# A change to a kernel

A Trainium2 kernel in raw Bass. Each change is traced through the code before it is run; then its result is given, and at the end why.

## The inputs

From the reference program:

~~~python
kernel_name = 'mk_gnn_ffn_d1_gnn_r8_44c12b'
~~~

The reference program's inputs, by name, type and shape:

~~~text
x: float32 [6250, 256]
src: int32 [106250]
dst: int32 [106250]
edge_type_400: int32 [106250]
L0_gnn_rel1: float32 [400, 256]
L0_gnn_W_in1: float32 [256, 256]
L0_gnn_W_out1: float32 [256, 256]
L0_gnn_W_loop1: float32 [256, 256]
L0_gnn_b1: float32 [256]
L0_gnn_rel2: float32 [400, 256]
L0_gnn_W_in2: float32 [256, 256]
L0_gnn_W_out2: float32 [256, 256]
L0_gnn_W_loop2: float32 [256, 256]
L0_gnn_b2: float32 [256]
L0_gnn_res: float32 [1]
L0_gnn_mu_w: float32 [256, 256]
L0_gnn_mu_b: float32 [256]
L0_ffn_Wr: float32 [256, 8]
L0_ffn_br: float32 [8]
L0_ffn_W1: float32 [8, 256, 512]
L0_ffn_b1: float32 [8, 512]
L0_ffn_W2: float32 [8, 512, 256]
L0_ffn_b2: float32 [8, 256]
L0_ffn_gamma: float32 [256]
L0_ffn_beta: float32 [256]
~~~

## The kernel

This version passes the check below. Parts that the changes do not touch are left out, as marked.

~~~python
from contextlib import ExitStack
import concourse.bass as bass
from concourse import mybir
ALU = mybir.AluOpType
ACT = mybir.ActivationFunctionType
F32 = mybir.dt.float32
I32 = mybir.dt.int32
U32 = mybir.dt.uint32
F32R = mybir.dt.float32r
AX_X = mybir.AxisListType.X
ds = bass.ds
P = 128
NODES, DIM = 6250, 256
DC = DIM // P
CHUNK = 2 * P
CHUNKS = -(-NODES // CHUNK)
# ... lines 17 to 20 left out
GROUP = 4
RING = 16
GROUPS_IN_RING = RING // GROUP
TILES_HALF = -(-HALF // (P * RING)) * RING
TILES = 2 * TILES_HALF
GROUPS = TILES // GROUP
STEPS = TILES // RING
WIN = 80
PAIRS = GROUPS // 2
# ... lines 30 to 37 left out
TYPE_ROWS = GROUPS // 2
# ... lines 39 to 49 left out
BUFS = 4
CAPACITY = float(-(-NODES * 5 // (4 * EXPERTS)))
def wait_past(eng, sem, value):
    if not isinstance(value, int) or value > 0:
        eng.wait_ge(sem, value)
def wait_apart(eng, sem, value, passed):
    if not isinstance(value, int) or value > 0:
        eng.wait_ge(sem, value)
        eng.sem_inc(passed, 1)
def over_chunks(eng, *stages, ring=2, deep=None):
    unroll = deep or ring
    def turn(c, step, q):
        for lag, stage in stages:
            if not isinstance(c, int) or 0 <= c - lag < CHUNKS:
# ... lines 64 to 67 left out
    last = max(lag for lag, _ in stages)
    apart = 2 if deep else 1 - -last // ring
# ... lines 70 to 74 left out
    for c in range(CHUNKS // unroll * unroll, CHUNKS + last):
        turn(c, c // unroll, c % unroll)
class Scope:
# ... lines 78 to 82 left out
        self.nc.clear_and_free_semaphores(self.sems)
        self.nc.all_engine_barrier()
    def sb(self, name, shape, dt=F32):
        return self.ctx.enter_context(self.nc.sbuf_tensor(f"{self.name}_{name}", shape, dt))
    def ps(self, name, shape, dt=F32):
        return self.ctx.enter_context(self.nc.psum_tensor(f"{self.name}_{name}", shape, dt))
    def sem(self, name):
        self.sems.append(self.nc.alloc_semaphore(f"{self.name}_{name}"))
        return self.sems[-1]
def parts(c):
    return LAST_PARTS if isinstance(c, int) and c == CHUNKS - 1 else 2
def width(c):
    return P * parts(c)
def rows_of(dram, c, n=2):
    return dram[ds(c * CHUNK, n * P), :].rearrange("(j p) d -> p j d", p=P)
def product(pe, out, a, b, first=True, last=True):
# ... lines 99 to 104 stand in the diff
    with ExitStack() as ctx:
        s = Scope(nc, ctx, "set")
        dst_i = s.sb("dst_i", [P, TILES], I32)
        types_i = s.sb("types_i", [P, 2 * GROUP * P], I32)
        real = s.sb("real", [P, TILES])
        reach = s.sb("reach", [P, 2, PAIRS])
        ends = s.sb("ends", [P, 2])
        spread = s.sb("spread", [P, 2, PAIRS])
        half_at = s.sb("half_at", [P, PAIRS])
        acc_at = s.sb("acc_at", [P, PAIRS])
        span = s.sb("span", [P, PAIRS])
        span_max = s.sb("span_max", [P, 1])
        x_rows = s.sb("x_rows", [P, BUFS, 2, DIM])
        e_rows = s.sb("e_rows", [P, BUFS, 2, DIM])
        stats = s.sb("stats", [P, BUFS, 2, 6])
        mv = s.sb("mv", [P, BUFS, 2, 2])
        rstd = s.sb("rstd", [P, BUFS, 2])
        tr = [s.ps(f"tr{b}", [P, DC, CHUNK]) for b in range(BUFS)]
# ... lines 123 to 146 left out
        passed = s.sem("passed")
        block = ctx.enter_context(nc.Block())
        @block.sync
        def _(sp):
# ... lines 151 to 162 left out
        def _(pool):
# ... lines 164 to 185 left out
        def _(dve):
            def lowest_and_highest(c, *place):
                if isinstance(c, int) and c == 1:
                    dve.wait_ge(tables, 1)
                    dve.scalar_tensor_tensor(real[:], K["dst"][:], float(FAR), K["dst"][:],
                                             ALU.is_lt, ALU.mult).then_inc(chain, 1)
                    dve.tensor_reduce(reach[:, 0], K["dst"][:].rearrange("p (g t) -> p g t", t=2 * GROUP), AX_X,
                                      ALU.min).then_inc(reached, 1)
                    dve.wait_ge(chain, 1)
                    dve.tensor_reduce(reach[:, 1], real[:].rearrange("p (g t) -> p g t", t=2 * GROUP), AX_X,
                                      ALU.max).then_inc(reached, 1)
            def of_all_rows(c, *place):
                if isinstance(c, int) and c == 5:
                    dve.wait_ge(reach_turned, 1)
                    for h, op in enumerate((ALU.min, ALU.max)):
                        dve.tensor_reduce(ends[0:PAIRS, h:h + 1], turned[0:PAIRS, h], AX_X, op).then_inc(ends_done, 1)
                    for h, sign in enumerate((-1.0, 1.0)):
                        dve.wait_ge(ends_done, h + 1)
                        dve.tensor_scalar(spread[0:PAIRS, h], K["ident"][0:PAIRS, 0:PAIRS], ends[0:PAIRS, h:h + 1], sign,
                                          ALU.mult, ALU.mult).then_inc(spread_done, 1)
            def edge_tables(c, *place):
                if not isinstance(c, int) or c != 3:
# ... lines 208 to 210 left out
                dve.tensor_tensor(K["dst_rel"][:].rearrange("p (g t) -> p g t", t=2 * GROUP),
                                  K["dst"][:].rearrange("p (g t) -> p g t", t=2 * GROUP),
                                  minus_gmin.unsqueeze(2).to_broadcast([P, PAIRS, 2 * GROUP]), ALU.add).then_inc(chain, 1)
                dve.tensor_tensor(acc_at[:], half_at[:], minus_gmin, ALU.subtract).then_inc(chain, 1)
# ... lines 215 to 226 left out
                dve.tensor_scalar(K["minus_type"][:], K["type_of"][:], -1.0, None, ALU.mult).then_inc(chain, 1)
                dve.tensor_copy(K["ident_r"][:], K["ident"][:]).then_inc(chain, 1)
            def moments(c, b, n):
# ... lines 230 to 233 left out
                for j in range(2):
                    wait_apart(dve, stats_done, 2 * c + 1 + j, passed)
                    dve.bn_aggr(mv[:, b, j], stats[:, b, j]).then_inc(mv_done, 1)
            def normalize(c, b, n):
# ... lines 238 to 240 left out
                for j in range(2):
                    ins = dve.tensor_scalar(e_rows[:, b, j], x_rows[:, b, j], mv[:, b, j, 0:1],
                                            rstd[:, b, j:j + 1], ALU.subtract, ALU.mult)
# ... lines 244 to 248 left out
        def _(pe):
            pe.wait_ge(consts, 9)
            def transpose(c, b, n):
                pe.wait_ge(emb_done, c + 1)
                wait_past(pe, copied, c + 1 - BUFS)
                for k in range(DC):
                    for j in range(2):
                        ins = pe.transpose(tr[b][:, k, j * P:(j + 1) * P],
                                           e_rows[:, b, j, k * P:(k + 1) * P], K["ident"][:])
                ins.then_inc(tr_done, 1)
            def turn_reach(c, *place):
                if isinstance(c, int) and c == 2:
# ... lines 261 to 264 left out
            def widen_ends(c, *place):
                if isinstance(c, int) and c == 2:
# ... lines 267 to 273 left out
        def _(act):
# ... lines 275 to 279 left out
            act.copy(K["dst"][:], dst_i[:]).then_inc(tables, 1)
            act.wait_ge(types_in, 16)
            act.copy(K["typ"][0:TYPE_ROWS], types_i[0:TYPE_ROWS]).then_inc(tables, 1)
            act.wait_ge(consts, 9)
            def copy(c, b, n):
                act.wait_ge(tr_done, c + 1)
                act.copy(columns(K, ds(c, 1)).rearrange("p o k n -> p (o k) n"), tr[b][:]).then_inc(copied, 1)
            def clear(c, b, n):
                act.copy(K["acc"][:, ds(c * CHUNK, CHUNK), :], K["zeros"][:]).then_inc(zeroed, 1)
                act.copy(K["deg"][:, ds(c * CHUNK, CHUNK)],
                         K["zeros"][:].rearrange("p n k -> p (n k)")[:, 0:CHUNK]).then_inc(zeroed, 1)
            over_chunks(act, (0, copy), (0, clear), ring=BUFS)
def over_groups(eng, *stages, rolled=False):
    def turn(i, q):
        for lag, stage in stages:
            step = i + (q - lag) // GROUPS_IN_RING
            g = GROUPS_IN_RING * i + q - lag
            if not isinstance(g, int) or 0 <= g < GROUPS:
                stage(g, (q - lag) % GROUPS_IN_RING, step)
    apart = 2 if rolled else STEPS
    for i in range(apart):
        for q in range(GROUPS_IN_RING):
            turn(i, q)
    if rolled:
        with eng.Fori(apart, STEPS) as i:
            for q in range(GROUPS_IN_RING):
                turn(i, q)
    for t in range(max(lag for lag, _ in stages)):
        turn(STEPS + t // GROUPS_IN_RING, t % GROUPS_IN_RING)
def phase_edges(nc, K, layer, nodes, rel, nodes_t, matrices):
    first = layer == 0
    with ExitStack() as ctx:
        s = Scope(nc, ctx, f"edge{layer}")
        rel_hi = s.sb("rel_hi", [P, RCHUNKS, DIM], F32R)
        rel_lo = s.sb("rel_lo", [P, FULL, DIM], F32R)
        pick = s.sb("pick", [P, P], F32R)
        hot = s.sb("hot", [P, 2, RCHUNKS, GROUP * P], F32R)
        w_raw = K["work"][:].rearrange("p a b f -> p (a b f)")
        xg = [w_raw.rearrange("p (t d) -> p t d", d=DIM), s.sb("xg", [P, RING // 2, DIM])[:]]
        rel_sb = xg[1][:, RING // 2 - RCHUNKS:, :]
        m_hi = s.sb("m_hi", [P, 2, GROUP, DIM + 2], F32R)
        m_lo = s.sb("m_lo", [P, 2, GROUP, DIM], F32R)
        sel = s.sb("sel", [P, GROUPS_IN_RING, GROUP * WIN + P - WIN], F32R)
        sums_sb = s.sb("sums_sb", [WIN, 2, DIM + 2])
        shifted = s.sb("shifted", [P, GROUP])
        win_base = s.sb("win_base", [P, 1])
        rg = [s.ps(f"rg{b}", [P, GROUP, DIM]) for b in range(2)]
        typ = [s.ps(f"typ{b}", [P, GROUP * P]) for b in range(2)]
# ... lines 328 to 333 stand in the diff
        rel_in = s.sem("rel_in")
# ... lines 335 to 340 stand in the diff
        hot_act = s.sem("hot_act")
        rel_done = s.sem("rel_done")
        rel_tile = s.sem("rel_tile")
        messages = s.sem("messages")
        hi_done = s.sem("hi_done")
        lo_done = s.sem("lo_done")
        filled = s.sem("filled")
        summed = s.sem("summed")
        sums_copied = s.sem("sums_copied")
        turned = s.sem("turned")
        added = s.sem("added")
        win_step = s.sem("win_step")
        win_selected = s.sem("win_selected")
        win_summed = s.sem("win_summed")
        win_added = s.sem("win_added")
        passed = s.sem("passed")
        matrices_in = s.sem("matrices_in")
        if first:
# ... lines 359 to 362 left out
        def _(sp):
# ... lines 364 to 368 left out
            if first:
                sp.wait_ge(rel_in, 48)
                for at in range(0, CHUNKS, 5):
                    chunks = slice(at, at + 5)
                    sp.dma_start(nodes_t[chunks].rearrange("c p f -> p c f"),
                                 columns(K, chunks).rearrange("p c k n -> p c (k n)")).then_inc(columns_out, 16)
            sp.wait_ge(messages, GROUPS - 2)
            for k, matrix in enumerate(matrices):
                sp.dma_start(w_raw[:, k * DC * DIM:(k + 1) * DC * DIM].rearrange("p (c m) -> p c m", c=DC),
                             matrix.rearrange("(c p) m -> p c m", p=P)).then_inc(matrices_in, 16)
            sp.wait_ge(matrices_in, 16 * len(matrices))
            if first:
                sp.wait_ge(columns_out, 16 * CHUNKS // 5)
        @block.gpsimd
        def _(pool):
            def gather(g, q, i):
                if isinstance(g, int) and g == GROUPS_IN_RING - 1:
                    pool.wait_ge(rel_split, 3)
                for t in range(GROUP):
                    if t < GROUP - 1:
                        wait_past(pool, rel_tile, (GROUP - 1) * (g - 2) + t + 1)
                    else:
# ... lines 391 to 403 stand in the diff
                    act.activation(hot[:, q % 2, c], typ[q % 2][:], ACT.Abs,
                                   bias=K["minus_type"][:, c:c + 1]).then_inc(distances, 1)
            def one_hot(g, q, i):
                for c in range(HOT_ACT):
                    act.wait_ge(distances, HOT_ACT * g + c + 1)
                    ins = act.activation(hot[:, q % 2, c], hot[:, q % 2, c].bitcast(F32), ACT.Relu,
                                         bias=1.0, scale=-1.0)
                ins.then_inc(hot_act, 1)
            def copy_sums(g, q, i):
                if q % 2 == 1:
                    act.wait_ge(summed, g // 2 + 1)
                    act.copy(sums_sb[:, q // 2], sums[q // 2][0:WIN, :]).then_inc(sums_copied, 1)
            def clear(c):
                if c == 0:
                    act.wait_ge(columns_out, 16 * CHUNKS // 5)
                act.copy(K["acc"][:, ds(ACC_W + c * CHUNK, CHUNK), :], K["zeros"][:]).then_inc(cleared, 1)
            def clear_one(g, q, i):
                if first and CLEAR_AT <= g < CLEAR_AT + CHUNKS:
                    clear(g - CLEAR_AT)
            def later(stage):
                def run(g, q, i):
                    if not isinstance(g, int) or g > 0:
# ... lines 426 to 430 left out
            with act.If(widest >= WIN):
                if first:
                    for c in range(CHUNKS):
                        clear(c)
                over_groups(act, (0, later(distance)), (2, high), (0, later(one_hot)), rolled=True)
            with act.Else():
                over_groups(act, (0, later(distance)), (2, high), (0, later(one_hot)), (3, copy_sums), (0, clear_one))
        @block.vector
        def _(dve):
            dve.memset(rel_sb[:, FULL, :], 0.0).then_inc(rel_zero, 1)
            dve.memset(sel[:].bitcast(F32), 0.0).then_inc(filled, 1)
            def one_hot(g, q, i):
                dve.wait_ge(distances, HOT_ACT * (g + 1))
                for c in range(HOT_ACT, RCHUNKS):
                    ins = dve.tensor_scalar(hot[:, q % 2, c], typ[q % 2][:], K["type_of"][:, c:c + 1], None,
                                            ALU.is_equal)
                ins.then_inc(hot_done, 1)
# ... lines 448 to 462 stand in the diff
            def add(b, base, acc_at):
                part = K["acc"][:, ds(acc_at, WIN), :]
                ins = dve.tensor_tensor(part, part, sums_t[b][:, 0:DC, :].rearrange("p k n -> p n k"), ALU.add)
                if first:
                    part = K["deg"][:, ds(base, WIN)]
                    ins = dve.tensor_tensor(part, part, sums_t[b][:, DC, :], ALU.add)
                return ins
            def short():
                def one_window(g, q, i):
                    select(sel_at(q, 0, GROUP * WIN).rearrange("p (t n) -> p t n", n=WIN),
                           K["dst_rel"][:, ds(GROUP * g, GROUP)])
                def add_window(g, q, i):
                    if q % 2 == 0:
                        return
                    p = g // 2
                    half_at = 0 if p < PAIRS // 2 else ACC_W
                    acc_at = dve.value_load(K["acc_at"][0:1, p:p + 1], min_val=half_at, max_val=half_at + ACC_W - WIN)
                    dve.wait_ge(turned, p + 1)
                    wait_past(dve, added, p)
# ... lines 482 to 488 stand in the diff
                    dve.wait_ge(cleared, CHUNKS)
                def pick_row(g, q, i):
                    if q % 2 == 0:
                        wait_past(dve, typ_done, g)
                        wait_past(dve, picked, 2 * i + q // 2)
                        dve.tensor_copy(pick[0:TYPE_ROWS], K["ident"][0:TYPE_ROWS, ds(2 * i + q // 2, 1)]
                                        .to_broadcast([TYPE_ROWS, P])).then_inc(picked, 1)
                def all_windows(g, q, i):
                    half_at = dve.value_load(K["half_at"][0:1, ds(2 * i + q // 2, 1)], min_val=0, max_val=ACC_W)
                    dve.memset(win_base[:], -float(WIN)).then_inc(win_step, 1)
                    with dve.Fori(0, WINDOWS) as w:
                        dve.wait_ge(win_step, g * (2 * WINDOWS + 1) + 2 * w + 1)
                        dve.tensor_scalar(win_base[:], win_base[:], float(WIN), None, ALU.add).then_inc(win_step, 1)
                        dve.wait_ge(win_step, g * (2 * WINDOWS + 1) + 2 * w + 2)
                        dve.tensor_scalar(shifted[:], K["dst"][:, ds(GROUP * g, GROUP)], win_base[:, 0:1], None,
                                          ALU.subtract).then_inc(win_step, 1)
                        dve.wait_ge(win_step, g * (2 * WINDOWS + 1) + 2 * w + 3)
                        select(sel_at(q, 0, GROUP * WIN).rearrange("p (t n) -> p t n", n=WIN),
# ... lines 507 to 513 stand in the diff
            dve.wait_ge(rel_in, 48)
            dve.tensor_copy(rel_hi[:], rel_sb).then_inc(rel_split, 1)
            dve.wait_ge(rel_split, 1)
            dve.tensor_tensor(rel_lo[:], rel_sb[:, 0:FULL, :], rel_hi[:, 0:FULL, :].bitcast(F32),
                              ALU.subtract).then_inc(rel_split, 1)
            dve.tensor_tensor(rel_hi[32:32 + REST, FULL, :], rel_sb[32:32 + REST, FULL, :],
                              rel_hi[32:32 + REST, FULL, :].bitcast(F32), ALU.subtract).then_inc(rel_split, 1)
            dve.memset(m_hi[:, :, :, DIM:].bitcast(F32), 0.0).then_inc(filled, 1)
            dve.wait_ge(filled, 2)
            dve.memset(m_hi[:, :, :, DIM:DIM + 1].bitcast(F32), 1.0).then_inc(filled, 1)
            widest = dve.value_load(K["span"][0:1, 0:1], min_val=0, max_val=2 * FAR)
            with dve.If(widest >= WIN):
                long()
            with dve.Else():
                short()
        @block.tensor
        def _(pe):
            def spread_types(g, q, i):
                if isinstance(g, int):
                    row = K["ident_r"][0:TYPE_ROWS, g // 2:g // 2 + 1].to_broadcast([TYPE_ROWS, P])
# ... lines 534 to 536 left out
                pe.matmul(typ[q % 2][:], row, K["typ"][0:TYPE_ROWS, q % 2 * GROUP * P:(q % 2 + 1) * GROUP * P],
                          start=True, stop=True).then_inc(typ_done, 1)
            def spread_later(g, q, i):
                if not isinstance(g, int) or g > 1:
                    spread_types(g, q, i)
            def relation_rows(g, q, i):
                if isinstance(g, int) and g == 0:
                    pe.wait_ge(rel_split, 3)
                    pe.wait_ge(filled, 3)
                pe.wait_ge(hot_done, g + 1)
                pe.wait_ge(hot_act, g + 1)
                for t in range(GROUP):
                    for c in range(RCHUNKS):
                        for part in (rel_hi, rel_lo) if c < FULL else (rel_hi,):
                            ins = pe.matmul(rg[q % 2][:, t, :], hot[:, q % 2, c, t * P:(t + 1) * P], part[:, c, :],
                                            start=(c == 0 and part is rel_hi), stop=(c == FULL))
                    if t < GROUP - 1:
                        ins.then_inc(rel_tile, 1)
# ... lines 555 to 562 stand in the diff
                                        stop=(q % 2 == 1 and t == GROUP - 1))
                    if q % 2 == 1:
                        ins.then_inc(summed, 1)
                def turn_over(g, q, i):
                    if q % 2 == 0:
                        return
                    pe.wait_ge(sums_copied, g // 2 + 1)
                    for k in range(DC):
                        ins = pe.transpose(sums_t[q // 2][:, k, :], sums_sb[:, q // 2, k * P:(k + 1) * P],
                                           K["ident"][0:WIN, 0:WIN])
                    if first:
                        ins = pe.transpose(sums_t[q // 2][:, DC, :],
                                           sums_sb[:, q // 2, DIM:DIM + 1].to_broadcast([WIN, P]),
                                           K["ident"][0:WIN, 0:WIN])
                    ins.then_inc(turned, 1)
                over_groups(pe, (4, one_window), (2, relation_rows), (0, spread_later), (4, turn_over))
            def long():
                def sum_window(q):
                    for k in range(DC):
                        for part in (m_hi, m_lo):
                            for t in range(GROUP):
                                ins = pe.matmul(sums_t[0][:, k, :], part[:, q % 2, t, k * P:(k + 1) * P],
                                                sel_at(q, t, WIN), start=(part is m_hi and t == 0),
                                                stop=(part is m_lo and t == GROUP - 1))
                    if first:
                        for t in range(GROUP):
                            ins = pe.matmul(sums_t[0][:, DC, :], K["ones_r"][:], sel_at(q, t, WIN),
# ... lines 590 to 596 stand in the diff
                        sum_window(q).then_inc(win_summed, 1)
                    pe.wait_ge(win_added, (g + 1) * WINDOWS + 1)
                    pe.sem_inc(summed, 1)
                over_groups(pe, (4, all_windows), (2, relation_rows), (0, spread_later), rolled=True)
            spread_types(0, 0, 0)
            spread_types(1, 1, 0)
            widest = pe.value_load(K["span"][0:1, 0:1], min_val=0, max_val=2 * FAR)
            with pe.If(widest >= WIN):
                long()
            with pe.Else():
                short()
def phase_dense(nc, K, layer, prev_t, next_t, next_rows, b, tail=None):
    first = layer == 0
    with ExitStack() as ctx:
        s = Scope(nc, ctx, f"dense{layer}")
        n_mat = 3 if first else 4
# ... lines 613 to 615 left out
        rows = work[:, 1].rearrange("p b (j d) -> p b j d", j=2)
# ... lines 617 to 622 left out
        tr = [s.ps(f"tr{k}", [P, 2, DIM]) for k in range(2)]
        own = lin if first else [s.ps(f"own{k}", [P, DC, CHUNK]) for k in range(2)]
# ... lines 625 to 628 left out
        halves = [slice(k * n_mat * DC * DIM // 2, (k + 1) * n_mat * DC * DIM // 2) for k in range(2)]
# ... lines 630 to 640 left out
        if first:
# ... lines 642 to 677 left out
        passed = s.sem("passed")
# ... lines 679 to 687 left out
        def low_part(eng, h, c, b):
            eng.wait_ge(scaled_hi, 2 * c + h + 1)
            wait_past(eng, lin_done, c - 1)
            eng.tensor_tensor(scaled[1][:, b, h], sums(h, c).rearrange("p n k -> p k n"),
                              scaled[0][:, b, h].bitcast(F32), ALU.subtract).then_inc(scaled_lo[h], 1)
        @block.sync
        def _(sp):
            def load(c, b, n, d, m):
# ... lines 696 to 698 left out
                if isinstance(c, int) and c == 3 and not first:
# ... lines 700 to 709 left out
            def store_rows(c, b, n, d, m):
                sp.wait_ge(rows_done, c + 1)
                sp.dma_start(rows_of(next_rows, c), rows[:, b]).then_inc(rows_out[b], 16)
            def store_x2(c, b, n, d, m):
# ... lines 714 to 716 left out
                sp.dma_start(rows_of(xl_dram, c, parts(c)), rows[:, b, 0:parts(c)]).then_inc(rows_out[b], 16)
            if first:
# ... lines 719 to 721 left out
            if not first:
                sp.wait_ge(route_in, 32)
            for k in range(2):
                times = (CHUNKS + 1 - k) // 2
                sp.wait_ge(rows_out[k], 16 * times)
                if first:
                    sp.wait_ge(t_out[k], 16 * times)
            if not first:
# ... lines 730 to 732 left out
        def _(pool):
            def previous_low(c, b, n, d, m):
                pool.wait_ge(prev_hi, c + 1)
                wait_past(pool, lin_done, c - 1)
                pool.tensor_tensor(prev_parts[1][:, b], prev[:, d], prev_parts[0][:, b].bitcast(F32),
                                   ALU.subtract).then_inc(prev_lo, 1)
            def scaled_low(c, b, n, d, m):
                low_part(pool, 1, c, b)
            if first:
# ... lines 742 to 745 left out
            def inverse_deviation(c, b, n, d, m):
                pool.wait_ge(mv_done, 2 * c + parts(c))
                wait_past(pool, rows_done, c - 1)
                at = slice(0, parts(c))
                pool.tensor_tensor(rstd[:, b, at], mv[:, b, at, 1], K["eps"][:, at], ALU.add).then_inc(rstd_done, 1)
                pool.tensor_tensor(minus_mean[:, b, at], mv[:, b, at, 0], minus_one[:, at], ALU.mult)\
# ... lines 752 to 756 left out
                pool.tensor_tensor(minus_mean[:, b, at], minus_mean[:, b, at], rstd[:, b, at], ALU.mult)\
                    .then_inc(centred, 1)
            def add_bias(c, b, n, d, m):
                if isinstance(c, int) and c == 0:
                    pool.wait_ge(mub_in, 16)
                pool.wait_ge(x_in[d], 16 * (m + 1))
                pool.tensor_tensor(xb[:, d], xb[:, d], mub_sb[:].unsqueeze(1).to_broadcast([P, 2, DIM]),
                                   ALU.add).then_inc(xb_done, 1)
            def h_low(c, b, n, d, m):
                pool.wait_ge(h_hi, c + 1)
                wait_past(pool, mu_done, c - 1)
                at = slice(0, width(c))
                pool.tensor_tensor(h_parts[1][:, b, :, at], h_t[:, b, :, at], h_parts[0][:, b, :, at].bitcast(F32),
                                   ALU.subtract).then_inc(h_lo, 1)
            over_chunks(pool, (0, previous_low), (4, inverse_deviation), (2, h_low), (2, add_bias), deep=DEEP)
        @block.vector
        def _(dve):
            def clamp(a, z):
                at = slice(a * CHUNK, z * CHUNK)
                dve.tensor_scalar(K["deg"][:, at], K["deg"][:, at], 1.0, None, ALU.max).then_inc(clamped, 1)
            if first:
                clamp(0, 2)
            def scale(c, b, n, d, m):
                if first:
                    if isinstance(c, int) and c in (0, 2):
# ... lines 782 to 784 left out
                for h in range(2):
                    dve.tensor_tensor(sums(h, c), sums(h, c), degrees(c).unsqueeze(2).to_broadcast([P, CHUNK, DC]),
                                      ALU.mult).then_inc(scaled_done, 1)
                if isinstance(c, int) and c == 1:
                    clamp(2, CHUNKS)
            def scaled_low(c, b, n, d, m):
                low_part(dve, 0, c, b)
                if not first:
                    low_part(dve, 1, c, b)
            def combine(c, b, n, d, m):
                dve.wait_ge(lin_done, c + 1)
                wait_past(dve, h_lo, c - 1)
                at = slice(0, width(c))
                dve.tensor_tensor(h_t[:, b, :, at], lin[b][:, :, at],
                                  degrees(c)[:, at].unsqueeze(1).to_broadcast([P, DC, width(c)]),
                                  ALU.mult).then_inc(normed, 1)
                dve.wait_ge(normed, c + 1)
                dve.tensor_tensor(h_t[:, b, :, at], h_t[:, b, :, at], own[b][:, :, at], ALU.add).then_inc(combined, 1)
            def residual(c, b, n, d, m):
                dve.wait_ge(tanh_done, DC * c + DC)
                at = slice(0, width(c))
                dve.scalar_tensor_tensor(h_t[:, b, :, at], h_t[:, b, :, at], K["res"][:, 0:1], prev[:, d, :, at],
                                         ALU.mult, ALU.add).then_inc(h_done, 1)
            def moments(c, b, n, d, m):
                dve.wait_ge(mu_done, c + 1)
                dve.wait_ge(xb_done, c + 1)
                at = slice(0, parts(c))
# ... lines 812 to 816 left out
                for j in range(parts(c)):
                    wait_apart(dve, stats_done, 2 * c + 1 + j, passed)
                    dve.bn_aggr(mv[:, b, j], stats[:, b, j]).then_inc(mv_done, 1)
            def columns_low(c, b, n, d, m):
                dve.wait_ge(cols_hi, c + 1)
                at = slice(0, width(c))
                dve.tensor_tensor(part(1, c)[:, :, at], tr[b][:, :, at], part(0, c)[:, :, at].bitcast(F32),
                                  ALU.subtract).then_inc(cols_lo, 1)
            def weights_low(c, *place):
                if isinstance(c, int) and c == 0:
                    for k, half in enumerate(halves):
                        dve.wait_ge(w_hi, k + 1)
                        dve.tensor_tensor(w[1][:].rearrange("p a c m -> p (a c m)")[:, half], w_raw[:, half],
                                          w[0][:].rearrange("p a c m -> p (a c m)")[:, half].bitcast(F32),
                                          ALU.subtract).then_inc(w_lo, 1)
            if first:
                over_chunks(dve, (1, weights_low), (3, residual), (1, scaled_low), (0, scale), deep=DEEP)
            else:
                over_chunks(dve, (0, weights_low), (4, moments), (2, residual), (0, scaled_low), (1, combine),
# ... lines 836 to 841 stand in the diff
                for h in range(2):
                    pe.wait_ge(scaled_lo[h], c + 1)
                if first:
                    wait_past(pe, tanh_done, 2 * c - 2)
                else:
                    wait_past(pe, combined, c - 1)
                at = slice(0, width(c))
                for o in range(DC):
                    cols = slice(o * P, (o + 1) * P)
                    for k in range(DC):
                        product(pe, own[b][:, o, at], [v[:, 2, k, cols] for v in w],
                                [v[:, b, k, at] for v in prev_parts], k == 0, not first and k == DC - 1)
                    for h in range(2):
                        for k in range(DC):
                            ins = product(pe, lin[b][:, o, at], [v[:, h, k, cols] for v in w],
                                          [v[:, b, h, k, at] for v in scaled], not first and h == 0 and k == 0,
                                          h == 1 and k == DC - 1)
                ins.then_inc(lin_done, 1)
            def to_rows(c, b, n, d, m):
                pe.wait_ge(h_done, c + 1)
                wait_past(pe, rows_done, c - 1)
                for j in range(parts(c)):
                    for k in range(DC):
                        ins = pe.transpose(tr[b][:, j, k * P:(k + 1) * P], h_t[:, b, k, j * P:(j + 1) * P],
# ... lines 866 to 875 left out
            def to_columns(c, b, n, d, m):
                pe.wait_ge(rows_done, c + 1)
                wait_past(pe, cols_lo, c - 1)
                for k in range(DC):
                    for j in range(parts(c)):
                        ins = pe.transpose(tr[b][:, k, j * P:(j + 1) * P], rows[:, b, j, k * P:(k + 1) * P],
                                           K["ident"][:])
                ins.then_inc(tr_done, 1)
            if first:
# ... lines 885 to 888 left out
        def _(act):
            act.dma_start(b_sb[:], b.rearrange("(c p) -> p c", p=P), allow_slow_non_contiguous=True).then_inc(b_in, 16)
            if not first:
                act.dma_start(mub_sb[:], mu_b.partition_broadcast(P)).then_inc(mub_in, 16)
            def matrices_high(c, *place):
                if isinstance(c, int) and c == 0:
                    for half in halves:
                        act.copy(w[0][:].rearrange("p a c m -> p (a c m)")[:, half], w_raw[:, half]).then_inc(w_hi, 1)
            def previous_high(c, b, n, d, m):
                act.wait_ge(prev_in[d], 16 * (m + 1))
                wait_past(act, lin_done, c - 1)
                act.copy(prev_parts[0][:, b], prev[:, d]).then_inc(prev_hi, 1)
            def first_previous_high(c, *place):
                if isinstance(c, int) and c == 0:
                    previous_high(c, *place)
            def later_previous_high(c, *place):
                if not isinstance(c, int) or c > 0:
                    previous_high(c, *place)
            def scaled_high(c, b, n, d, m):
                if not first:
                    wait_past(act, lin_done, c - 1)
                for h in range(2):
                    if first:
                        wait_apart(act, scaled_done, 2 * c + h + 1, act_passed)
                    act.copy(scaled[0][:, b, h], sums(h, c).rearrange("p n k -> p k n")).then_inc(scaled_hi, 1)
            def h_high(c, b, n, d, m):
                act.wait_ge(h_done, c + 1)
                wait_past(act, mu_done, c - 1)
                at = slice(0, width(c))
                act.copy(h_parts[0][:, b, :, at], h_t[:, b, :, at]).then_inc(h_hi, 1)
            def normalize(c, b, n, d, m):
# ... lines 920 to 922 left out
                for j in range(parts(c)):
                    ins = act.activation(rows[:, b, j], x2[:, d, j], ACT.Identity, bias=minus_mean[:, b, j:j + 1],
                                         scale=rstd[:, b, j:j + 1])
                ins.then_inc(rows_done, 1)
            def clear(c, b, n, d, m):
                for h in range(2):
                    wait_apart(act, scaled_lo[h], c + 1, act_passed)
                    act.copy(K["acc"][:, ds(h * ACC_W + c * CHUNK, CHUNK), :], K["zeros"][:]).then_inc(cleared, 1)
            def tanh(c, b, n, d, m):
                if isinstance(c, int) and c == 0:
                    wait_apart(act, b_in, 16, act_passed)
                if first:
# ... lines 935 to 939 left out
                at = slice(0, width(c))
                for o in range(DC):
                    act.activation(h_t[:, b, o, at], lin[b][:, o, at] if first else h_t[:, b, o, at], ACT.Tanh,
                                   bias=b_sb[:, o:o + 1]).then_inc(tanh_done, 1)
            def copy_rows(c, b, n, d, m):
                act.wait_ge(tr_done, c + 1)
                wait_past(act, rows_out[b], 16 * n)
                act.copy(rows[:, b, 0:parts(c)], tr[b][:, 0:parts(c)]).then_inc(rows_done, 1)
            def copy_columns(c, b, n, d, m):
                act.wait_ge(tr_done, c + 1)
                wait_past(act, cols_hi, c)
                whole = not isinstance(c, int) or (c + 1) * CHUNK <= NODES
                real = CHUNK if whole else NODES - c * CHUNK
                at = slice(0, width(c))
                for k in range(DC):
                    act.activation(cols[:, k, 0:real], tr[b][:, k, 0:real], ACT.Copy,
                                   accum_out=K["node_sums"][:, k, ds(c, 1)])
                act.copy(part(0, c)[:, :, at], tr[b][:, :, at]).then_inc(cols_hi, 1)
            if first:
# ... lines 959 to 963 left out
def phase_ffn(nc, K, x2_dram, xl_dram, W1, b1, W2, b2, gamma, beta, out):
    with ExitStack() as ctx:
# ... lines 966 to 978 left out
        w1 = [carve(TOP, DC, HID, part=area) for _ in range(2)]
# ... lines 980 to 1009 left out
        down = [s.ps(f"down{k}", [P, 2, DIM]) for k in range(2)]
# ... lines 1011 to 1041 left out
        passed = s.sem("passed")
# ... lines 1043 to 1045 left out
        def _(sp):
# ... lines 1047 to 1050 left out
            for k, e in enumerate(chosen):
# ... lines 1052 to 1054 left out
            for k, e in enumerate(chosen):
                sp.dma_start(w2_raw[:, k], W2[ds(e, 1)].rearrange("o (c p) d -> p (o c) d", p=P)).then_inc(experts_in, 16)
                sp.dma_start(b2_sb[:, k], b2[ds(e, 1)].rearrange("o d -> (o d)").partition_broadcast(P)).then_inc(experts_in, 16)
            def load(c, b, n):
                wait_past(sp, o_done, c - 1)
                at = slice(0, parts(c))
# ... lines 1061 to 1069 left out
        def _(pool):
            pool.wait_ge(small_in, 32)
            pool.wait_ge(weighted, 4)
            def add_bias(c, b, n):
                pool.wait_ge(rows_in[b], 32 * (n + 1))
                at = slice(0, parts(c))
                for v, k in ((xl, 2), (x2, 1)):
                    pool.tensor_tensor(v[:, b, at], v[:, b, at], affine[:, k].unsqueeze(1).to_broadcast([P, parts(c), DIM]),
                                       ALU.add).then_inc(biased, 1)
            def inverse_deviation(c, b, n):
                at = slice(0, parts(c))
# ... lines 1081 to 1087 left out
        def _(dve):
# ... lines 1089 to 1095 left out
            dve.tensor_copy(mean_b, mean[:].unsqueeze(2).to_broadcast([P, DC, P])).then_inc(mean_ready, 1)
            dve.wait_ge(logits_done, 1)
            link(dve.scalar_tensor_tensor(lg[:], route[:, 0:EXPERTS], 1.0 / NODES, K["br"][:], ALU.mult, ALU.add))
            def softmax(turn):
                link(dve.tensor_reduce(one[:, 0:1], lg[:], AX_X, ALU.max))
                dve.tensor_scalar(lg[:], lg[:], one[:, 0:1], None, ALU.subtract).then_inc(shifted, 1)
# ... lines 1102 to 1104 left out
                link(dve.tensor_scalar(rw[:], ex[:], one[:, 2:3], None, ALU.mult))
            softmax(1)
            link(dve.tensor_scalar(cap[:], rw[:], float(NODES), CAPACITY, ALU.mult, ALU.max))
            link(dve.reciprocal(cap[:], cap[:]))
            link(dve.scalar_tensor_tensor(lg[:], cap[:], CAPACITY, rw[:], ALU.mult, ALU.mult))
# ... lines 1110 to 1112 left out
            dve.tensor_tensor(lg[:, 0:1], top[:, 1:2], top[:, 0:1], ALU.subtract).then_inc(shifted, 1)
# ... lines 1114 to 1116 left out
            link(dve.tensor_tensor(w_top[:, 1:2], ex[:, 0:1], w_top[:, 0:1], ALU.mult))
            for k in range(TOP):
                for half in range(2):
                    dve.wait_ge(w1_hi, 2 * k + half + 1)
                    at = slice(half * HID // 2, (half + 1) * HID // 2)
                    dve.tensor_tensor(w1[1][:, k, :, at], w1_raw[:, k, :, at], w1[0][:, k, :, at].bitcast(F32),
                                      ALU.subtract).then_inc(w1_lo, 1)
            dve.wait_ge(experts_in, 64)
            for k in range(TOP):
                dve.tensor_scalar(w2_raw[:, k], w2_raw[:, k], w_top[:, k:k + 1], None, ALU.mult).then_inc(weighted, 1)
            dve.tensor_scalar(affine[:, 2], b2_sb[:, 0], w_top[:, 0:1], None, ALU.mult).then_inc(weighted, 1)
            dve.wait_ge(weighted, 3)
            dve.scalar_tensor_tensor(affine[:, 2], b2_sb[:, 1], w_top[:, 1:2], affine[:, 2], ALU.mult,
                                     ALU.add).then_inc(weighted, 1)
            def w2_low(c, *place):
                if isinstance(c, int) and c == 0:
                    dve.wait_ge(w2_split, 1)
                    dve.tensor_tensor(w2[1], w2_raw, w2[0].bitcast(F32), ALU.subtract).then_inc(w2_split, 1)
            def low(half):
                def stage(c, b, n):
                    dve.wait_ge(hid_hi, 2 * c + half + 1)
                    at = slice(half * U // 2, (half + 1) * U // 2)
                    to = slice(0, width(c))
                    dve.tensor_tensor(hid[1][:, b, at, to], full[:, half, :, to], hid[0][:, b, at, to].bitcast(F32),
                                      ALU.subtract).then_inc(hid_lo, 1)
                return stage
            def moments(c, b, n):
                dve.wait_ge(down_done, c + 1)
                dve.wait_ge(biased, 2 * c + 2)
                at = slice(0, parts(c))
                dve.tensor_tensor(y[:, b, at], down[b][:, at], xl[:, b, at], ALU.add).then_inc(y_done, 1)
# ... lines 1148 to 1150 left out
                for j in range(parts(c)):
                    wait_apart(dve, stats_done, 2 * c + 1 + j, passed)
                    dve.bn_aggr(mv[:, b, j], stats[:, b, j]).then_inc(mv_done, 1)
            def finish(c, b, n):
                dve.wait_ge(rstd_done, 2 * c + 2)
                at = slice(0, parts(c))
                for j in range(parts(c)):
                    dve.tensor_scalar(y[:, b, j], y[:, b, j], mv[:, b, j, 0:1], rstd[:, b, j:j + 1],
                                      ALU.subtract, ALU.mult).then_inc(z_done, 1)
                dve.wait_ge(z_done, 2 * c + parts(c))
                dve.tensor_tensor(y[:, b, at], y[:, b, at], affine[:, 0].unsqueeze(1).to_broadcast([P, parts(c), DIM]),
                                  ALU.mult).then_inc(g_done, 1)
                dve.wait_ge(g_done, c + 1)
                wait_past(dve, stored[b], 16 * n)
                dve.tensor_tensor(o[:, b, at], y[:, b, at], x2[:, b, at], ALU.add).then_inc(o_done, 1)
            over_chunks(dve, (2, moments), (0, low(0)), (2, finish), (0, low(1)), (0, w2_low))
        @block.tensor
        def _(pe):
            pe.wait_ge(mean_ready, 1)
# ... lines 1170 to 1175 stand in the diff
                        pe.wait_ge(w1_lo, u // (HC // 2) + 1)
                    wait_past(pe, gelu_done, U * c + u - 3)
                    for k in range(DC):
                        ins = product(pe, up[u % 4][:, 0:width(c)],
                                      [w[:, u // HC, k, (u % HC) * P:(u % HC + 1) * P] for w in w1],
                                      [K["ln_parts"][:, part, ds(c, 1), k, 0:width(c)].rearrange("p o n -> p (o n)")
                                       for part in range(2)],
                                      k == 0, k == DC - 1)
                    ins.then_inc(up_done, 1)
            def narrow(c, b, n):
                pe.wait_ge(hid_lo, 2 * c + 2)
                wait_past(pe, y_done, c - 1)
                if isinstance(c, int) and c == 0:
                    pe.wait_ge(w2_split, 2)
                for j in range(parts(c)):
                    for u in range(U):
                        ins = product(pe, down[b][:, j, :], [h[:, b, u, j * P:(j + 1) * P] for h in hid],
# ... lines 1193 to 1197 left out
        def _(act):
# ... lines 1199 to 1204 left out
            for k in range(TOP):
                act.wait_ge(w1_in[k], 16)
                for half in range(2):
                    at = slice(half * HID // 2, (half + 1) * HID // 2)
                    act.copy(w1[0][:, k, :, at], w1_raw[:, k, :, at]).then_inc(w1_hi, 1)
            act.wait_ge(b1_in, 16 * TOP)
            def w2_high(c, *place):
                if isinstance(c, int) and c == 0:
                    act.wait_ge(weighted, 2)
                    act.copy(w2[0], w2_raw).then_inc(w2_split, 1)
            def gelu(half):
                def stage(c, b, n):
                    wait_past(act, hid_lo, 2 * c + half - 1)
                    if isinstance(c, int) and c == 0:
# ... lines 1219 to 1225 left out
            def high(half):
                def stage(c, b, n):
                    act.wait_ge(gelu_done, U * c + (half + 1) * U // 2)
                    wait_past(act, down_done, c - 1)
                    to = slice(0, width(c))
                    act.copy(hid[0][:, b, half * U // 2:(half + 1) * U // 2, to], full[:, half, :, to]).then_inc(hid_hi, 1)
                return stage
            over_chunks(act, (0, gelu(0)), (0, high(0)), (0, gelu(1)), (0, high(1)), (0, w2_high))
def build(nc, a, out):
# ... lines 1235 to 1240 left out
    with ExitStack() as ctx:
        K = {}
# ... lines 1243 to 1250 left out
        at = -(-nc.sbuf_base // 32) * 32
# ... lines 1252 to 1256 left out
        keep("ident_r", [P, P], F32R)
# ... lines 1258 to 1265 left out
        with ExitStack() as edge_tables:
            for name, shape, dt in (("dst", [P, TILES], F32), ("dst_rel", [P, TILES], F32),
                                    ("acc_at", [P, PAIRS], I32),
                                    ("half_at", [P, PAIRS], I32), ("span", [P, 1], I32),
                                    ("src", [P, TILES], I32), ("typ", [P, 2 * GROUP * P], F32R)):
# ... lines 1271 to 1283 left out
def kernel(**inputs):
# ... lines 1285 to 1288 left out
    def by_tiles(v, fill):
        out = np.full((2, TILES_HALF * P), fill, v.dtype)
        out[:, :HALF] = v.reshape(2, HALF)
        return out.reshape(TILES, P)
# ... lines 1293 to 1307 left out
~~~

## The check

Each version is built for the chip and then run in the instruction-level simulator with its race detector on. The run must end, and the outputs must be finite and agree with the reference within bounds. A version can fail by a data race, a semaphore race, a deadlock, NaN or inf, wrong values, a read of memory that it has not written, or a refusal by the build. The simulator fills memory that was never written with NaN and refuses most reads of bytes that still belong to an earlier tile.

## Change 1, to the kernel above

~~~diff
--- before.py
+++ after.py
@@ -99,6 +99,9 @@
     pe.matmul(out, a[1], b[0], start=first, stop=False)
     pe.matmul(out, a[0], b[1], start=False, stop=False)
     return pe.matmul(out, a[0], b[0], start=False, stop=last)
+def keep_clock(pe, K, out, times):
+    for _ in range(times):
+        pe.matmul(out, K["ident_r"][:], K["ident_r"][:].unsqueeze(1).to_broadcast([P, 2, P]), start=True, stop=True)
 def columns(K, chunks):
     return K["acc"][:, ACC_W:, :].rearrange("p n k -> p (n k)").rearrange("p (c k n) -> p c k n", k=DC, n=CHUNK)[:, chunks]
 def phase_setup(nc, K, x, dst_tiles, src_tiles, res, emb, types):
@@ -328,6 +331,9 @@
         small = [s.ps(f"small{b}", [P, 512]) for b in range(2)]
         sums = [v[:, 0:DIM + 2] for v in small]
         sums_t = [v[:, 512 - (DC + 1) * WIN:].rearrange("p (k n) -> p k n", n=WIN) for v in small]
+        def tiles_of(g):
+            last = isinstance(g, int) and g == GROUPS - 1
+            return (slice(0, GROUP - 1), slice(GROUP - 1, GROUP)) if last else (slice(0, GROUP),)
         def sel_at(q, t, width):
             return sel[:, q, t * WIN:t * WIN + width]
         rel_zero = s.sem("rel_zero")
@@ -335,6 +341,7 @@
         rel_split = s.sem("rel_split")
         picked = s.sem("picked")
         typ_done = s.sem("typ_done")
+        last_in = s.sem("last_in")
         gathered = [s.sem(f"gathered{q}") for q in range(GROUPS_IN_RING)]
         hot_done = s.sem("hot_done")
         distances = s.sem("distances")
@@ -391,13 +398,15 @@
                         wait_past(pool, rel_done, g - 1)
                     at = K["src"][:, GROUP * g + t:GROUP * g + t + 1]
                     pool.indirect_dma_start(xg[q // 2][:, GROUP * (q % 2) + t, :], None, nodes,
-                                            bass.IndirectOffsetOnAxis(ap=at, axis=0)).then_inc(gathered[q], 16)
+                                            bass.IndirectOffsetOnAxis(ap=at, axis=0))\
+                        .then_inc(last_in if GROUP * g + t == TILES - 1 else gathered[q], 16)
             over_groups(pool, (0, gather))
         @block.scalar
         def _(act):
             def high(g, q, i):
-                act.wait_ge(messages, g + 1)
-                act.copy(m_hi[:, q % 2, :, 0:DIM], rg[q % 2][:]).then_inc(hi_done, 1)
+                for k, tiles in enumerate(tiles_of(g)):
+                    act.wait_ge(messages, g + k + 1)
+                    act.copy(m_hi[:, q % 2, tiles, 0:DIM], rg[q % 2][:, tiles]).then_inc(hi_done, 1)
             def distance(g, q, i):
                 act.wait_ge(typ_done, g + 1)
                 for c in range(HOT_ACT):
@@ -448,15 +457,23 @@
             def one_hot_later(g, q, i):
                 if not isinstance(g, int) or g > 0:
                     one_hot(g, q, i)
+            def product_of(q, tiles):
+                rows = xg[q // 2][:, GROUP * (q % 2) + tiles.start:GROUP * (q % 2) + tiles.stop, :]
+                dve.tensor_tensor(rg[q % 2][:, tiles], rows, rg[q % 2][:, tiles], ALU.mult).then_inc(messages, 1)
             def message(g, q, i):
-                at = slice(GROUP * (q % 2), GROUP * (q % 2 + 1))
-                dve.wait_ge(gathered[q], 16 * GROUP * (i + 1))
+                tiles = tiles_of(g)[0]
+                dve.wait_ge(gathered[q], 16 * GROUP * i + 16 * tiles.stop)
                 dve.wait_ge(rel_done, g + 1)
-                dve.tensor_tensor(rg[q % 2][:], xg[q // 2][:, at, :], rg[q % 2][:], ALU.mult).then_inc(messages, 1)
+                product_of(q, tiles)
+            def last_message(g, q, i):
+                if isinstance(g, int) and g == GROUPS - 1:
+                    dve.wait_ge(last_in, 16)
+                    product_of(q, tiles_of(g)[1])
             def low(g, q, i):
-                dve.wait_ge(hi_done, g + 1)
-                dve.tensor_tensor(m_lo[:, q % 2], rg[q % 2][:], m_hi[:, q % 2, :, 0:DIM].bitcast(F32),
-                                  ALU.subtract).then_inc(lo_done, 1)
+                for k, tiles in enumerate(tiles_of(g)):
+                    dve.wait_ge(hi_done, g + k + 1)
+                    dve.tensor_tensor(m_lo[:, q % 2, tiles], rg[q % 2][:, tiles],
+                                      m_hi[:, q % 2, tiles, 0:DIM].bitcast(F32), ALU.subtract).then_inc(lo_done, 1)
             def select(out, dst):
                 return dve.tensor_tensor(out, K["node_iota"][:].unsqueeze(1).to_broadcast([P, GROUP, WIN]),
                                          dst.unsqueeze(2).to_broadcast([P, GROUP, WIN]), ALU.is_equal)
@@ -482,7 +499,7 @@
                     if first and p == PAIRS // 2:
                         dve.wait_ge(cleared, CHUNKS)
                     add(q // 2, acc_at - half_at, acc_at).then_inc(added, 1)
-                over_groups(dve, (2, message), (2, one_window), (4, add_window), (2, low), (0, one_hot_later))
+                over_groups(dve, (2, message), (2, one_window), (2, last_message), (4, add_window), (2, low), (0, one_hot_later))
             def long():
                 dve.sem_inc(win_added, 1)
                 if first:
@@ -507,7 +524,7 @@
                                shifted[:]).then_inc(win_selected, 1)
                         dve.wait_ge(win_summed, g * WINDOWS + w + 1)
                         add(0, w * WIN, half_at + w * WIN).then_inc(win_added, 1)
-                over_groups(dve, (0, pick_row), (2, message), (2, low), (0, one_hot_later), (3, all_windows),
+                over_groups(dve, (0, pick_row), (2, message), (2, last_message), (2, low), (0, one_hot_later), (3, all_windows),
                             rolled=True)
                 dve.wait_ge(win_added, GROUPS * WINDOWS + 1)
             one_hot(0, 0, 0)
@@ -555,8 +572,12 @@
                 ins.then_inc(rel_done, 1)
             def short():
                 def one_window(g, q, i):
+                    if g == GROUPS - 1:
+                        keep_clock(pe, K, rg[(q + 1) % 2][:, 0].rearrange("p (k n) -> p k n", n=P), 18)
                     pe.wait_ge(lo_done, g + 1)
                     for t in range(GROUP):
+                        if g == GROUPS - 1 and t == GROUP - 1:
+                            pe.wait_ge(lo_done, g + 2)
                         lhs = sel_at(q, t, P)
                         pe.matmul(sums[q // 2][:], lhs, m_hi[:, q % 2, t, :], start=(q % 2 == 0 and t == 0), stop=False)
                         ins = pe.matmul(sums[q // 2][:, 0:DIM], lhs, m_lo[:, q % 2, t, :], start=False,
@@ -590,7 +611,7 @@
                                             start=(t == 0), stop=(t == GROUP - 1))
                     return ins
                 def all_windows(g, q, i):
-                    wait_apart(pe, lo_done, g + 1, passed)
+                    wait_apart(pe, lo_done, g + len(tiles_of(g)), passed)
                     with pe.Fori(0, WINDOWS) as w:
                         pe.wait_ge(win_selected, g * WINDOWS + w + 1)
                         pe.wait_ge(win_added, g * WINDOWS + w + 1)
@@ -836,6 +857,7 @@
                             (6, columns_low), deep=DEEP)
         @block.tensor
         def _(pe):
+            keep_clock(pe, K, tr[0][:].rearrange("p j (k n) -> p (j k) n", n=P)[:, 0:2], 40 if first else 26)
             pe.wait_ge(w_lo, 2)
             def linear(c, b, n, d, m):
                 pe.wait_ge(prev_lo, c + 1)
@@ -1170,6 +1192,7 @@
             for k in range(DC):
                 ins = pe.matmul(route[:, 0:EXPERTS], mean_b[:, k], K["wr"][:, k], start=(k == 0), stop=(k == DC - 1))
             ins.then_inc(logits_done, 1)
+            keep_clock(pe, K, down[1][:, 0].rearrange("p (k n) -> p k n", n=P), 70)
             def widen(c, b, n):
                 for u in range(U):
                     if isinstance(c, int) and c == 0 and u % (HC // 2) == 0:
~~~

### Trace

1. Hunks in order.
   - `keep_clock` issues `times` matmuls of `ident_r` against its broadcast, `[P, 2, P]`, into `out`.
   - `tiles_of(g)` gives tiles 0..2 and 3 for the last group, otherwise 0..3.
   - A new semaphore `last_in` takes the increment of the last gather.
   - `high` splits by tiles, touching `m_hi`, `rg`, `messages` and `hi_done`.
   - `message` is cut to the first piece, `last_message` does tile 3, and `low` splits. These touch `rg`, `m_lo`, `messages`, `hi_done` and `lo_done`.
   - Both DVE `over_groups` calls gain `(2, last_message)`.
   - PE `one_window` gains 18 filler matmuls and a second `lo_done` wait. `all_windows` waits for `g + len(tiles_of(g))`.
   - `phase_dense` gains 40 or 26 fillers into `tr[0]`, and `phase_ffn` gains 70 into `down[1]`.

2. Is the filler legal? Stationary and moving operands are both F32R from SBUF. The output is 256 fp32 columns, 1 KiB, inside one bank. In `rg[..][:, 0]` the 256 columns split as k=2, n=128. In `tr[0]` the view `(j k) n` has 4 blocks, of which 0:2 are taken. `down[1][:, 0]` also gives 2 by 128. The shapes match `[P, 2, P]`.

3. Who uses `rg[(q + 1) % 2]` when the filler runs? GROUPS is a multiple of 4, since each half has a multiple of 16 tiles, so the last group has q = 3 and the filler goes to `rg[0]`, tile 0. Its last user is group GROUPS-2. On PE, `one_window(GROUPS-2)` already waited for `lo_done` at GROUPS-1, which `low(GROUPS-2)` raises after its read. That `low` waited for the matching `hi_done`. No later group enters `rg[0]`. This filler is ordered by `pe.wait_ge(lo_done, g + 1)` of the previous trip.

4. Dense filler: `tr[0]` is freshly allocated in a scope after a barrier, and its next writer is PE itself with a transpose. `ident_r` was written in setup (`dve.tensor_copy(K["ident_r"]...)`) and kept. In FFN, `down[1]` is first read by DVE after `down_done`, whose matmuls follow the fillers on PE. Where `route` lives is left out, so any sharing with `down[1]` cannot be judged; nothing printed shows one.

5. Gather counts. For the last group, `gathered[3]` receives three increments of 16 in its final turn. Each earlier turn gave 64. The wait is 64*(STEPS-1) + 48, which equals the full total, so all three must have landed. Tile 3 is covered by `last_in` at 16. For a middle group `tiles.stop` is 4 and the wait is 64*i + 64, as before. The pool loop is unrolled, so `GROUP * g + t == TILES - 1` holds exactly once.

6. Does the rolled path see the last group as an integer? With lag 2 the Fori body reaches g = GROUPS-3 at most. The tail `turn(STEPS + t // 4, t % 4)` at t = 1 gives g = GROUPS-1, an int, with step STEPS-1. Lag 4 on PE reaches it at t = 3. So `tiles_of`, `last_message` and `g + len(...)` agree: `lo_done` must reach GROUPS+1, and it does.

7. Deadlock? At turn GROUPS+1 DVE does `message`, `one_window`, `last_message`, `add_window(GROUPS-3)` and `low`. The last gather needs `rel_done` >= GROUPS-2, which PE supplies without this message. `turned` for GROUPS-3 needs `copy_sums` at turn GROUPS on ACT, before `high(GROUPS-1)`. ACT's second piece needs `messages` GROUPS+1, raised before `low`. No cycle.

8. Bytes of `m_hi[:, 1]`: `high(GROUPS-1)` waits on `messages`, which followed `rel_done` GROUPS, which follows PE's `one_window(GROUPS-3)` in program order. PE reads tile 3 only after `pe.wait_ge(lo_done, g + 2)`. The byte ranges are ordered.

9. Are the PSUM banks also kept apart? `rg[b]` is `[P, 4, 256]` fp32, 4096 bytes, i.e. two banks. Tiles 0 and 1 fill the first, and tiles 2 and 3 fill the second. The cut falls between tile 2 and tile 3, inside the second bank. DVE: `message(GROUPS-1)` multiplies tiles 0..2 and raises `messages` to GROUPS. It then runs the 320-element `select` in SBUF, waits for `last_in`, and `product_of(q, slice(3, 4))` reads and writes `rg[1]` tile 3. ACT meets `act.wait_ge(messages, g + 0 + 1)` at once and copies tiles 0..2, so it reads tile 2 in that same bank. Between this ACT copy and DVE's tile 3 product, DVE waits only for `last_in`, a DMA count. Nothing waits for `hi_done`. The bytes are disjoint, but the bank and all four quadrants are shared. The Trainium skill, "PSUM — Partial Sum Buffer", states that ScalarE and VectorE on one bank and quadrant at once collide, at disjoint columns too, and that accesses must be guarded by bank.

10. Does the DMA make it late enough? ACT's copy of 768 elements takes at least 640 ns at 1.2 GHz. The `select` at one element per cycle is about 330 ns plus overhead. If the last gather has landed, DVE enters the bank while ACT is still streaming. If it lands late, they may miss each other, but no semaphore guarantees it.

11. A second pair: after copy 0, ACT's `high` piece 1 reads tile 3 once `messages` is GROUPS+1. DVE's `low` piece 0 needs only `hi_done` GROUPS and reads tile 2. Both are in the second bank, and neither waits for the other. Only `add_window` stands between them on the DVE side. Before the change, message, high and low formed one chain per group.

12. Do the printed lines elsewhere keep engines apart by bank? DVE `one_hot` waits for `distances`, `HOT_ACT * (g + 1)`, although it only reads `typ` and writes other slices of `hot`. That wait holds DVE's read of `typ` behind ACT's reads of the same bank. The sharing of `small` by `sums` and `sums_t` is likewise chained through `sums_copied`, and through `add_window` running before the next `low`. The new split departs from that.

13. Weighing: counts, lifetimes, shapes and progress hold. The fault is the unordered ScalarE/VectorE access to the second bank of `rg[1]` in the last group, first the ACT copy of tile 2 against the DVE product of tile 3. Values would stay right where bytes alone are modelled, so a pass remains possible if only byte overlap is checked. The forecast is a data race reported as a PSUM bank conflict.

Verdict before the run: it fails with a data race (chance of passing: 42 in 100).

### Result

The version failed with a data race.

~~~text
PsumBankConflict: PSUM bank conflict (core 0): Activation READ(edge0_rg1) and the earlier DVE WRITE(edge0_rg1) both use PSUM bank 3, partitions 0-31, and nothing orders them: the earlier instruction is DVE instruction #1419 and engine Activation is only synchronized with DVE instructions through #1417.
Prior Instruction I-11728 : DVE TensorTensor wait:S[edge0_last_in]>=16 out=[dt.float32@edge0_rg1_set+768:[[1024, 128], [1, 256]]] in=[dt.float32@edge0_xg_set+1792:[[2048, 128], [1, 256]], dt.float32@edge0_rg1_set+768:[[1024, 128], [1, 256]]] op=AluOpType.mult  update:S[edge0_messages]++1
Current Instruction I-6542 : ACT TensorCopy wait:S[edge0_messages]>=208 out=[dt.float32r@edge0_m_hi_set+1032:[[2064, 128], [258, 3], [1, 256]]] in=[dt.float32@edge0_rg1_set:[[1024, 128], [1, 768]]]  update:S[edge0_hi_done]++1
~~~

## Trying a fix

Step 9 found this fault: the message's ACT copy of 768 elements of edge0_rg1 (I-6542, messages>=208) meets DVE's product at +768 (I-11728) in bank 3. A repair must order every such pair; cutting after GROUP // 2 tiles gives each piece its own bank and also closes step 11's pair.

~~~diff
--- before.py
+++ after.py
@@ -334,5 +334,5 @@
         def tiles_of(g):
             last = isinstance(g, int) and g == GROUPS - 1
-            return (slice(0, GROUP - 1), slice(GROUP - 1, GROUP)) if last else (slice(0, GROUP),)
+            return (slice(0, GROUP // 2), slice(GROUP // 2, GROUP)) if last else (slice(0, GROUP),)
         def sel_at(q, t, width):
             return sel[:, q, t * WIN:t * WIN + width]
@@ -400,5 +400,5 @@
                     pool.indirect_dma_start(xg[q // 2][:, GROUP * (q % 2) + t, :], None, nodes,
                                             bass.IndirectOffsetOnAxis(ap=at, axis=0))\
-                        .then_inc(last_in if GROUP * g + t == TILES - 1 else gathered[q], 16)
+                        .then_inc(last_in if GROUP * g + t >= TILES - GROUP // 2 else gathered[q], 16)
             over_groups(pool, (0, gather))
         @block.scalar
@@ -468,5 +468,5 @@
             def last_message(g, q, i):
                 if isinstance(g, int) and g == GROUPS - 1:
-                    dve.wait_ge(last_in, 16)
+                    dve.wait_ge(last_in, 16 * GROUP // 2)
                     product_of(q, tiles_of(g)[1])
             def low(g, q, i):
@@ -577,5 +577,5 @@
                     pe.wait_ge(lo_done, g + 1)
                     for t in range(GROUP):
-                        if g == GROUPS - 1 and t == GROUP - 1:
+                        if g == GROUPS - 1 and t == GROUP // 2:
                             pe.wait_ge(lo_done, g + 2)
                         lhs = sel_at(q, t, P)
~~~

Tiles 0..1 and 2..3 of rg[1] lie in different banks, and within each bank product, copy and subtraction remain one semaphore chain. The counts must follow: gathered[3] gets 32 in its last turn, last_in gets 32, and PE waits for the second lo_done before tile 2. Each DMA wait equals its full total. The remaining risk is a second fault in the dense or FFN fillers, whose PSUM neighbours are partly left out. Chance of passing: 85 in 100.

The patched version passed the check.

The run confirms that the patch cures the reported conflict; the patched version was not run on a chip. "must order every such pair" is false: the patch adds no order between ACT and DVE on different pieces, it puts them in different banks. It gives up part of the early start, since tile 2's product now also waits for the last gather. The fillers passed, but no run tested them alone.

## Why change 1 failed

The Trainium skill's PSUM page gives the rule: two engines must not be in one bank and quadrant at once. Before the change, `messages` and `hi_done` made product, copy and subtraction one chain over the whole group. By that page a chip would raise `PSUM_COLLISION` and mostly return wrong data to colliding reads whenever the two overlap, while a write that collided only with a read landed intact; not run.

The trace in hindsight. The forecast was right, and step 9 decided it. Step 13 left open whether only bytes are compared; the message settles that the bank is. Step 11's second pair, the ACT read of tile 3 against the `low` read of tile 2, is not named in the message and no run tested it alone. The patched version does not have it, because its pieces lie in different banks. Step 4 rested on left-out lines for where `route` lives.

To carry over. When one PSUM tile's work is split so that two engines may be on different pieces at once, compute the bank and the 32-partition quadrants of each piece. Pieces that share a 2 KiB bank and a quadrant need a wait between the engines even where the bytes are disjoint; pieces in different banks or different quadrants do not.
